# A change to a kernel

A Trainium2 kernel in raw Bass. Each change is traced through the code before it is run; then its result is given, and at the end why.

## The inputs

From the reference program:

~~~python
kernel_name = 'mk_gnn_preln_d1_gnn_r32_c5feb2'
_drawn_inputs = setup_inputs
def setup_inputs(seed: int=0):
    np.random.seed(seed)
    _w = jnp.asarray
    def _rec_inputs():
        import jax
        import jax.numpy as jnp
        _gk = jax.random.key(seed)
        x = -0.000202 + 1 * jax.random.normal(jax.random.fold_in(_gk, 1), (3125, 128), jnp.float32)
        src = jax.random.randint(jax.random.fold_in(_gk, 2), (50000,), 0, 3125, jnp.int32)
        dst = jax.random.randint(jax.random.fold_in(_gk, 3), (50000,), 0, 3125, jnp.int32)
        _o = jnp.argsort(dst, stable=True)
        src = src[_o]
        dst = dst[_o]
        edge_type_16 = jax.random.randint(jax.random.fold_in(_gk, 12), (50000,), 0, 16, jnp.int32)
        node_type_8 = jax.random.randint(jax.random.fold_in(_gk, 13), (3125,), 0, 8, jnp.int32)
        return (x, src, dst, edge_type_16, node_type_8)
    x, src, dst, edge_type_16, node_type_8 = _rec_inputs()
    def _L0_gnn_setup():
        import jax, jax.numpy as jnp
        import numpy as np
        N_NODES = 50000
        N_EDGES = 20000
        D = 128
        N_RELS = 16
        N_NTYPES = 8
        key = jax.random.key(seed)
        ks = jax.random.split(key, 9)
        return {'feats': jax.random.normal(ks[0], (N_NODES, D), dtype=jnp.float32), 'W_edge': jax.random.normal(ks[1], (N_RELS, D, D), dtype=jnp.float32) / np.sqrt(D), 'b_edge': jax.random.normal(ks[2], (N_RELS, D), dtype=jnp.float32) * 0.02, 'W_node': jax.random.normal(ks[3], (N_NTYPES, D, D), dtype=jnp.float32) / np.sqrt(D), 'b_node': jax.random.normal(ks[4], (N_NTYPES, D), dtype=jnp.float32) * 0.02, 'src': jax.random.randint(ks[5], (N_EDGES,), 0, N_NODES, dtype=jnp.int32), 'dst': jax.random.randint(ks[6], (N_EDGES,), 0, N_NODES, dtype=jnp.int32), 'ntypes': jax.random.randint(ks[7], (N_NODES,), 0, N_NTYPES, dtype=jnp.int32), 'etypes': jax.random.randint(ks[8], (N_EDGES,), 0, N_RELS, dtype=jnp.int32)}
    _L0_gnn_all = _L0_gnn_setup()
    _L0_gnn_in = {k: v for k, v in _L0_gnn_all.items() if k in ('W_edge', 'b_edge', 'W_node', 'b_node')}
    del _L0_gnn_all
    return {'x': x, 'src': src, 'dst': dst, 'edge_type_16': edge_type_16, 'node_type_8': node_type_8, 'L0_gnn_W_edge': _L0_gnn_in['W_edge'], 'L0_gnn_b_edge': _L0_gnn_in['b_edge'], 'L0_gnn_W_node': _L0_gnn_in['W_node'], 'L0_gnn_b_node': _L0_gnn_in['b_node']}
def setup_inputs(seed=0):
    import zlib
    import numpy as np
    out = dict(_drawn_inputs(seed))
    spreads = {}
    factors = {'L0_gnn_b_node': 7.548}
    for name, (base, spread) in spreads.items():
        noise = np.random.default_rng([zlib.crc32(name.encode()), seed]).standard_normal(out[name].shape)
        drawn = base * np.exp(spread * noise) if base else spread * noise
        out[name] = jnp.asarray(drawn.astype(out[name].dtype))
    for name, factor in factors.items():
        out[name] = (out[name] * factor).astype(out[name].dtype)
    return out
~~~

## The kernel

This version passes the check below. Parts that the changes do not touch are left out, as marked.

~~~python
import concourse.bass as bass
from concourse import mybir
from contextlib import ExitStack
F32, F16, I32 = mybir.dt.float32, mybir.dt.float16, mybir.dt.int32
ALU = mybir.AluOpType
ACT = mybir.ActivationFunctionType
AX = mybir.AxisListType
def gnn_layer(nc, x, src, dst, etype, ntype, w_edge, b_edge, w_node, b_node, out):
    N, D = x.shape
    E = src.shape[0]
    R = w_edge.shape[0]
    K = w_node.shape[0]
    P = 128
    NB = (N + P - 1) // P
    SEG = 8
    NLAST = N - (NB - 1) * P
    NT = (E + P - 1) // P
    NTF = E // P
    ELAST = E - NTF * P
    CH = (NT + P - 1) // P
    TC = CH * P
    PAIRS = (NT + 1) // 2
    W = 24
    W0 = 14
    RING = 4 * P
    PPB = 8
    LATE = 3
    NEAR = 2
    BODY = 4 * PPB
    ITERS = (PAIRS - LATE) // BODY
    assert PAIRS - LATE - ITERS * BODY == 1 and NB == 4 * ITERS + 1 and R * W <= 512
    AHEAD = 128
    TURN = 8
    H_SCALE = 4096.0
    MID = NB * P // 2
    assert MID <= 2048
    FETCH_PARTS = ((0, 9), (9, 17), (17, NB))
    assert 2 * (LATE + ITERS * BODY) <= NTF
    PADTYPE = 64
    PER = BODY + 2
    QUADS = (NT + 3) // 4
    WQ = 44
    CB = 7
    CA = 5
    CITERS = QUADS // (2 * CB)
    assert CITERS * 2 * CB == QUADS and 2 * QUADS == PAIRS and CB * WQ <= 512
    CN = NB * P + WQ
    RCW = NB * R * P // P
    h_table = nc.dram_tensor("h_table", (NB * P, 2 * D), F16, kind="Internal").ap()
    cnt_table = nc.dram_tensor("cnt_table", (NB, R, P), F32, kind="Internal").ap()
    rc_table = nc.dram_tensor("rc_table", (NB, R, P), F32, kind="Internal").ap()
    ctx = ExitStack()
    with ctx:
        def sb(name, shape, dt):
            return ctx.enter_context(nc.sbuf_tensor(name, shape, dt))
        def ps(name, shape, dt=F32):
            return ctx.enter_context(nc.psum_tensor(name, shape, dt))
        def sem(name):
            return ctx.enter_context(nc.semaphore(name))
# ... lines 60 to 65 left out
        MROWS = 3 * CH + 1
        meta_i = union_b[:, 0:MROWS * P].bitcast(I32).rearrange("p (c e) -> p c e", e=P)
        meta_f = union_b[:, MROWS * P:2 * MROWS * P].rearrange("p (c e) -> p c e", e=P)
        cnt_q = [union_b[0:R, 0:CN], union_a[0:R, 0:CN]]
# ... lines 70 to 76 left out
        vv = sb("vv", [P, 3, NB], F32)
        src_t = sb("src_t", [P, TC], I32)
        union_d = sb("union_d", [P, 3 * TC + QUADS], F32)
        dst_t = union_d[:, 0:TC]
# ... lines 81 to 83 left out
        rel = union_d[:, 2 * TC:3 * TC]
        seg = sb("seg", [P, TC], F32)
        relq = sb("relq", [P, 4 * QUADS], F16)
        et16 = sb("et16", [P, 4 * QUADS], F16)
        nviol = sb("nviol", [P, 2], F32)
        base_i = sb("base_i", [1, TC // 2], I32)
        ring_i = sb("ring_i", [1, TC // 2], I32)
        quad_i = sb("quad_i", [1, QUADS], I32)
        flag = sb("flag", [1, 1], I32)
        pair16 = sb("pair16", [P, PAIRS], F32)
        iota = sb("iota", [P, R * P + 1], F16)
        iota_w = iota[:, 0:R * W]
        iota1 = iota[:, 1:R * P + 1]
        id32 = sb("id32", [P, P], F32)
        id16 = sb("id16", [P, P], F16)
        ones = sb("ones", [P, P], F32)
        kcol = sb("kcol", [P, 1], F32)
        wmask = sb("wmask", [P, NB, K], F32)
        w_all = sb("w_all", [P, R + K, D], F32)
        bias = sb("bias", [P, D], F32)
        bsel = sb("bsel", [P, NB * P], F32)
        S = sb("S", [P, R, RING + W], F32)
        G = sb("G", [P, 2 * (BODY + LATE), 2 * D], F16)
        src_s = sb("src_s", [P, 2 * BODY], I32)
        seg_s = sb("seg_s", [P, 2 * BODY], F32)
        oh = sb("oh", [P, 4, 2, R * W], F16)
        union_c = sb("union_c", [P, 8 * CB * (R + WQ)], F16)
        tcnt = union_c[:, 0:8 * CB * R].rearrange("p (q t c) -> p q t c", q=2, t=R)
        ncnt = union_c[:, 8 * CB * R:].rearrange("p (q n c) -> p q n c", q=2, n=WQ)
        count_of = oh[:, :, :, :].rearrange("p o a c -> p (o a c)")[:, 0:WQ * 4 * CB].rearrange(
            "p (n c) -> p n c", n=WQ)
        assert NB * P <= 8 * CB * (R + WQ)
        fetch = union_c[:, 0:NB * P].rearrange("p (b e) -> p b e", e=P)
        src_row = sb("src_row", [P, 2, P], I32)
        src_r16 = sb("src_r16", [P, 2, P], F16)
        node_col = sb("node_col", [P, NB], F32)
        node_of = union_d.bitcast(F16)[:, 0:NB * P].rearrange("p (b e) -> p b e", e=P)
        dg = sb("dg", [P, 2, K, P], F16)
        hN = sb("hN", [P, 2, K, P], F32)
        viol = hN[:, :, :, :].rearrange("p q k n -> p (q k n)")
        bs = sb("bs", [64, 2, P], F32)
        os_ = sb("os", [P, 2, D], F32)
        nt_row = G[:, :, :].rearrange("p s d -> p (s d)").bitcast(I32)[:, 0:NB * P]
        goh = G[:, 8:8 + R * P // (2 * D), :].rearrange("p s d -> p (s d)")
        grc = sb("grc", [R, P], F32)
# ... lines 129 to 134 left out
        acc = [ps(f"acc{q}", [P, 512]) for q in range(4)]
        misc = ps("misc", [P, 512])
        node_ps = ps("node_ps", [P, K, P])
        out_ps = ps("out_ps", [P, P])
# ... lines 139 to 162 left out
        seg_ready = sem("seg_ready")
        viol_ready = sem("viol_ready")
        viol_sum = sem("viol_sum")
        flag_ready = sem("flag_ready")
        zeroed_s = sem("zeroed_s")
        mask_ready = sem("mask_ready")
        cvec = sem("cvec")
        c_oh = sem("c_oh")
        c_mm = sem("c_mm")
        c_out = sem("c_out")
        c_out_v = sem("c_out_v")
        rc_ready = sem("rc_ready")
        rc_stored = sem("rc_stored")
        issuing = sem("issuing")
        landed = [sem(f"landed{m}") for m in range(TURN)]
        staged = sem("staged")
        oh_ready = sem("oh_ready")
        pair_mm = sem("pair_mm")
        s_add = sem("s_add")
        rc_in = [sem("rc_in0"), sem("rc_in1")]
        scaled = sem("scaled")
        zeroed = sem("zeroed")
        dg_ready = sem("dg_ready")
        node_mm = sem("node_mm")
        hn_ready = sem("hn_ready")
        out_mm = sem("out_mm")
        fin = sem("fin")
        os_free = sem("os_free")
        row_in = [sem("row_in0"), sem("row_in1")]
        row_used = sem("row_used")
        count_set = sem("count_set")
        fetch_oh = sem("fetch_oh")
        fetch_mm = sem("fetch_mm")
        fetched = sem("fetched")
# ... lines 197 to 205 left out
        FLAG_MAX = 1 << 20
        def sp_load_rc(sp, b, p):
            sp.wait_ge(scaled, b + 1)
            sp.dma_start(rcb[:, p, :, :].rearrange("p t n -> p (t n)"),
                         rc_table[bass.ds(b, 1)].rearrange("o t n -> o (t n)").to_broadcast([P, R * P])
                         ).then_inc(rc_in[p], 16)
        def sp_load_row(sp, b, p):
            sp.wait_ge(row_used, b + 1)
            tile = 2 * (LATE + PPB * b + PPB - 1) + 1
            sp.dma_start(src_row[:, p, :],
                         src[bass.ds(tile * P, P)].rearrange("(o e) -> o e", o=1).to_broadcast([P, P])
                         ).then_inc(row_in[p], 16)
        def dve_fetch(dve, b, p, use, part):
            if part == 0:
                dve.wait_ge(row_in[p], (use + 1) * 16)
                nc.vector.tensor_scalar(src_r16[:, p, :], src_row[:, p, :], float(-MID), None,
                                        ALU.add).then_inc(row_used, 1)
                dve.wait_ge(fetch_mm, b + 1)
                dve.wait_ge(row_used, b + 3)
            first, end = FETCH_PARTS[part]
            nc.vector.tensor_tensor(fetch[:, first:end, :],
                                    src_r16[:, p:p + 1, :].to_broadcast([P, end - first, P]),
                                    node_of[:, first:end, :], ALU.is_equal).then_inc(fetch_oh, 1)
        def pe_fetch(pe, b, part):
            pe.wait_ge(fetch_oh, 3 * b + part + 1)
            if part == 0:
                pe.wait_ge(fetched, b + 1)
            for k in range(*FETCH_PARTS[part]):
                last = nc.tensor.matmul(misc[:, 0:2 * D], fetch[:, k, :], hh[:, k, :],
                                        start=(k == 0), stop=(k == NB - 1))
            if part == 2:
                last.then_inc(fetch_mm, 1)
        def act_fetch(act, b, g):
            act.wait_ge(fetch_mm, b + 2)
            nc.scalar.activation(G[:, 2 * (PPB * g + PPB - 1) + 1, :], misc[:, 0:2 * D],
                                 ACT.Copy).then_inc(fetched, 1)
        def sp_store(sp, b, p, use, rows=P):
            sp.wait_ge(fin, b + 3)
            sp.dma_start(out[bass.ds(b * P, rows), :], os_[0:rows, p, :]).then_inc(stored[p], 16)
            sp.wait_ge(stored[p], (use + 1) * 16)
            sp.sem_inc(os_free, 1)
        def act_node(act, b, p):
            act.wait_ge(node_mm, b + 1)
            for k in range(K):
                last = nc.scalar.activation(dg[:, p, k, :], id16[:, :], ACT.Copy,
                                            scale=wmask[:, bass.ds(b, 1), k])
            last.then_inc(dg_ready, 1)
        def act_node_out(act, b, p):
            act.wait_ge(node_mm, b + 3)
            act.wait_ge(out_mm, b + 1)
            nc.scalar.activation(bs[0:40, p, :], bsel[0:40, bass.ds(b * P, P)], ACT.Copy)
            nc.scalar.activation(hN[:, p, :, :], node_ps[:, :, :], ACT.Copy,
                                 scale=1.0 / H_SCALE).then_inc(hn_ready, 1)
        def act_zero(act, b, r):
            act.wait_ge(scaled, b + 3)
            nc.scalar.activation(S[:, :, r * P:(r + 1) * P], zeros3, ACT.Copy).then_inc(zeroed, 1)
        def pe_node(pe, b, p):
            pe.wait_ge(dg_ready, b + 1)
            pe.wait_ge(hn_ready, b + 1)
            for half in range(2):
                kk = slice(half * K // 2, (half + 1) * K // 2)
                for part in range(2):
                    last = nc.tensor.matmul(node_ps[:, kk, :],
                                            hh[:, bass.ds(b, 1), part * D:(part + 1) * D].rearrange("p o d -> p (o d)"),
                                            dg[:, p, kk, :], start=(part == 0), stop=(part == 1))
            last.then_inc(node_mm, 1)
        def pe_out_node(pe, b, p, into=None, rows=P):
            into = out_ps if into is None else into
            pe.wait_ge(hn_ready, b + 2)
            if into is out_ps:
                pe.wait_ge(fin, b + 2)
            for k in range(K):
                nc.tensor.matmul(into[0:rows, 0:D], hN[:, p, k, 0:rows], w_all[:, R + k, :],
                                 start=(k == 0), stop=False)
            nc.tensor.matmul(into[0:rows, 0:D], bs[0:40, p, 0:rows], bias[0:40, :], start=False, stop=False)
        def pe_out_edge(pe, b, p, half, into=None, rows=P):
            into = out_ps if into is None else into
            if half == 0:
                pe.wait_ge(scaled, b + 3)
            for t in range(half * R // 2, (half + 1) * R // 2):
                last = nc.tensor.matmul(into[0:rows, 0:D], Sn[:, p, t, 0:rows], w_all[:, t, :],
                                        start=False, stop=(t == R - 1))
            if half == 1:
                last.then_inc(out_mm, 1)
        def pe_out(pe, b, p):
            pe_out_node(pe, b, p)
            pe_out_edge(pe, b, p, 0)
            pe_out_edge(pe, b, p, 1)
        def dve_scale(dve, b, p, r, use, rows=P):
            dve.wait_ge(rc_in[p], (use + 1) * 16)
            dve.wait_ge(out_mm, b + 1)
            if rows == P:
                dve.wait_ge(zeroed, b + 1)
            nc.vector.tensor_tensor(Sn[:, p, :, 0:rows], S[:, :, r * P:r * P + rows], rcb[:, p, :, 0:rows],
                                    ALU.mult).then_inc(scaled, 1)
        def dve_finish(dve, b, p, result=None, rows=P):
            result = out_ps if result is None else result
            dve.wait_ge(out_mm, b + 3)
            dve.wait_ge(os_free, b + 1)
            nc.vector.scalar_tensor_tensor(os_[0:rows, p, :], result[0:rows, 0:D], 0.0,
                                           xs[0:rows, bass.ds(b, 1), :].rearrange("p o d -> p (o d)"),
                                           ALU.max, ALU.add).then_inc(fin, 1)
        def windows(row, c0, n, engine):
            got = []
            for v in range(0, n, 4):
                m = min(4, n - v)
                got += nc.values_load_multi_w_load_instructions(
                    row[0:1, bass.ds(c0 + v, m)], engines=[engine], min_val=0,
                    max_val=(RING - 1 if row is ring_i else N - 1),
                    skip_runtime_bounds_check_because="dst is a node; the path's test bounds it")[1]
            return got
        def slot_of(pair):
            return BODY + pair if pair < LATE else (pair - LATE) % BODY
        def is_fetched(pair, a):
            return a == 1 and pair != PAIRS - 1 and pair >= LATE and (pair - LATE) % PPB == PPB - 1
        def gathers_upto(pair, a):
            return 2 * pair + a - sum(is_fetched(p, 1) for p in range(pair))
        def wait_landed(engine, n):
            engine.wait_ge(landed[n % TURN], 16 * (n // TURN + 1))
        def gather(pool, slot, index, done):
            nc.gpsimd.indirect_dma_start(
                out=G[:, slot, :], out_offset=None, in_=h_table[:, :],
                in_offset=bass.IndirectOffsetOnAxis(ap=index, axis=0)).then_inc(done, 16)
        block = ctx.enter_context(nc.Block())
        @block.sync
        def _(sp):
            sp.wait_ge(xpad_set, 1)
            for c in range(5):
                full = min(5, NB - 1 - 5 * c)
                sp.dma_start(xs[:, 5 * c:5 * c + full, :],
                             x[5 * c * P:(5 * c + full) * P, :].rearrange("(b p) d -> p b d", p=P)
# ... lines 337 to 349 left out
            with sp.If(bad < 1):
# ... lines 351 to 361 left out
                def body(i, first):
                    for g in range(4):
                        if not (first and g < 2):
                            sp_load_row(sp, 4 * i + g, g % 2)
                        sp_load_rc(sp, 4 * i + g, g % 2)
                        if not (first and g < 2):
                            sp_store(sp, 4 * i + g - 2, g % 2, 2 * i + g // 2 - 1)
                body(0, True)
# ... lines 370 to 372 left out
                for b in (NB - 3, NB - 2, NB - 1):
                    sp_store(sp, b, b % 2, b // 2, NLAST if b == NB - 1 else P)
            with sp.Else():
                def one(b, p, use, rows=P):
                    sp.wait_ge(g_rc, b + 1)
                    sp.dma_start(rc_table[bass.ds(b, 1)].rearrange("o t n -> (o t) n"),
                                 grc[:, :]).then_inc(g_rcst, 16)
                    sp.wait_ge(g_rcst, (b + 1) * 16)
                    sp_load_rc(sp, b, p)
                    sp_store(sp, b, p, use, rows)
# ... lines 383 to 389 left out
        def _(pool):
# ... lines 391 to 393 left out
            nc.gpsimd.memset(bias[:, :], 0.0).then_inc(consts, 1)
            pool.wait_ge(consts, 1)
            nc.gpsimd.affine_select(out=id32[:, :], in_=id32[:, :], compare_op=ALU.not_equal, fill=1.0,
                                    base=0, pattern=[[-1, P]], channel_multiplier=1).then_inc(consts, 1)
            pool.wait_ge(consts, 3)
            nc.gpsimd.tensor_copy(id16[:, :], id32[:, :]).then_inc(consts, 1)
            with nc.allow_low_precision(reason="integers up to 2048 are exact in float16"):
                nc.gpsimd.iota(iota[:, :], pattern=[[1, R * P + 1]], base=0, channel_multiplier=0,
                               allow_small_or_imprecise_dtypes=True)
            nc.gpsimd.iota(pair16[:, :], pattern=[[16, PAIRS]], base=0, channel_multiplier=0,
                           allow_small_or_imprecise_dtypes=True).then_inc(consts, 1)
            pool.wait_ge(consts, 5)
            nc.gpsimd.iota(kcol[32:64, :], pattern=[[0, 1]], base=0, channel_multiplier=1,
                           allow_small_or_imprecise_dtypes=True).then_inc(consts, 1)
            pool.wait_ge(consts, 6)
            nc.gpsimd.iota(node_col[:, :], pattern=[[P, NB]], base=-MID, channel_multiplier=1,
                           allow_small_or_imprecise_dtypes=True)
            nc.gpsimd.memset(S[:, :, :], 0.0).then_inc(zeroed_s, 1)
            nc.gpsimd.memset(bsel[0:64, :], 0.0).then_inc(zeroed_s, 1)
            pool.wait_ge(src_ready, 1)
            pool.wait_ge(h_stored, 16 * 5)
            for j in range(LATE):
                for a in range(2):
                    gather(pool, 2 * (BODY + j) + a, src_t[:, 2 * j + a:2 * j + a + 1],
                           landed[2 * j + a])
            pool.wait_ge(flag_ready, 1)
            bad = pool.value_load(flag[0:1, 0:1], min_val=0, max_val=FLAG_MAX)
            pool.wait_ge(mask_ready, 1)
            with pool.If(bad < 1):
                for n in range(2 * LATE - NEAR):
                    wait_landed(pool, n)
                for pair in range(LATE, PAIRS):
                    u = (pair - LATE) % BODY
                    if u % PPB == 0:
                        pool.wait_ge(pair_mm, pair + min(PPB, PAIRS - pair + PPB - 1))
                    if u % (BODY // 2) == 0 and pair < PAIRS - 1:
                        pool.wait_ge(staged, (pair - LATE) // (BODY // 2) + 1)
                    for a in range(2):
                        if not is_fetched(pair, a):
                            n = gathers_upto(pair, a)
                            wait_landed(pool, n - NEAR)
                            pool.sem_inc(issuing, 1)
                            gather(pool, 2 * slot_of(pair) + a, src_s[:, 2 * u + a:2 * u + a + 1] if pair < PAIRS - 1 else
                                   src_t[:, 2 * pair + a:2 * pair + a + 1], landed[n % TURN])
            with pool.Else():
                for s in range(0, NB, SEG):
                    with pool.Fori(0, min(SEG, NB - s) * NT) as n:
                        pool.wait_ge(g_src, s * NT + n + 1)
                        pool.sem_inc(issuing, 1)
                        gather(pool, 0, src_s[:, 0:1], g_rows[s // SEG])
                        pool.wait_ge(g_rows[s // SEG], (n + 1) * 16)
        PARTS = [slice(0, 15), slice(15, NB)]
        @block.scalar
        def _(act):
            act.wait_ge(xpad_set, 1)
            nc.scalar.activation(vv[:, 1, :], vv[:, 1, :], ACT.Sqrt)
            row = 0
            for arr in (src, dst, etype):
                act.dma_start(meta_i[:, row:row + CH - 1, :],
# ... lines 453 to 467 left out
            def relu(c):
                act.wait_ge(rstd_ready, 1 if c < 3 else 2)
                for b in range(5 * c, 5 * c + 5):
                    last = nc.scalar.activation(hf[:, b, :], xs[:, b, :], ACT.Relu, scale=rstd[:, b:b + 1],
                                                bias=nmr[:, b:b + 1])
                last.then_inc(relu_done, 1)
            def high(c):
                act.wait_ge(relu_done, c + 1)
                nc.scalar.activation(hh[:, 5 * c:5 * c + 5, 0:D], hf[:, 5 * c:5 * c + 5, :],
                                     ACT.Copy).then_inc(hi_done, 1)
            def std(part):
                act.wait_ge(var_ready, part + 1)
                nc.scalar.activation(vv[:, 2, PARTS[part]], vv[:, 0, PARTS[part]], ACT.Sqrt).then_inc(std_ready, 1)
# ... lines 481 to 485 left out
            act.wait_ge(meta_tr, 2)
            nc.scalar.activation(dst_t[:, :], acc[1][:, :], ACT.Copy).then_inc(dst_out, 1)
            relu(3)
            high(2)
            high(3)
            nc.scalar.activation(src_t[:, :], acc[0][:, 0:TC], ACT.Copy).then_inc(src_ready, 1)
            act.wait_ge(meta_tr, 4)
            nc.scalar.activation(et_t[:, :], acc[2][:, :], ACT.Copy).then_inc(et_out, 1)
            nc.scalar.activation(et16[:, :], acc[2][:, 0:4 * QUADS], ACT.Copy).then_inc(et_out, 1)
            nc.scalar.activation(nt_t[:, :], misc[:, 0:NB], ACT.Copy).then_inc(et_out, 1)
            for s in (zeroed, hn_ready, fetched):
                act.sem_inc(s, 1)
            act.wait_ge(consts, 6)
            act.wait_ge(meta_tr, 4)
            act.wait_ge(h_ready, 5)
            nc.scalar.activation(count_of, iota_w[:, 0:WQ].unsqueeze(2).to_broadcast([P, WQ, 4 * CB]),
                                 ACT.Copy).then_inc(count_set, 1)
            for buf in cnt_q:
                nc.scalar.activation(buf, zcol[0:R, :].to_broadcast([R, CN]), ACT.Copy).then_inc(cnt_zeroed, 1)
            act.wait_ge(src_ready, 1)
            act.wait_ge(flag_ready, 1)
            bad = act.value_load(flag[0:1, 0:1], min_val=0, max_val=FLAG_MAX)
            with act.If(bad < 1):
                H = BODY // 2
                def stage(i, half):
                    c0 = 2 * LATE + 2 * BODY * i + 2 * H * half
                    nc.scalar.activation(src_s[:, 2 * H * half:2 * H * (half + 1)],
                                         src_t[:, bass.ds(c0, 2 * H)], ACT.Copy)
                    nc.scalar.activation(seg_s[:, 2 * H * half:2 * H * (half + 1)],
                                         seg[:, bass.ds(c0, 2 * H)], ACT.Copy).then_inc(staged, 1)
                act.wait_ge(seg_ready, 1)
                stage(0, 0)
                stage(0, 1)
                act.wait_ge(cnt_zeroed, 2)
                for i in range(CITERS):
                    for q in range(2):
                        batch = 2 * i + q
                        at = windows(quad_i, batch * CB, CA, mybir.EngineType.Activation)
                        act.wait_ge(c_mm, batch + 2)
                        for v in range(CA):
                            last = nc.scalar.activation(cnt_q[(q + v) % 2][:, bass.ds(at[v], WQ)],
                                                        acc[2 + q][0:R, v * WQ:(v + 1) * WQ], ACT.Copy)
                        last.then_inc(c_out, 1)
                act.wait_ge(mask_ready, 1)
                act_node(act, 0, 0)
                nc.scalar.activation(node_of, node_col[:, :].unsqueeze(2).to_broadcast([P, NB, P]),
                                     ACT.Copy).then_inc(count_set, 1)
                act.wait_ge(ind_ready, 1)
                def body(i, first):
                    for g in range(4):
                        b = 4 * i + g
                        act_node_out(act, b, g % 2)
                        if not (first and g == 0):
                            act_zero(act, b - 1, (g - 1) % 4)
                        act_node(act, b + 1, (g + 1) % 2)
                        act_fetch(act, b, g)
                        if g % 2 == 1:
                            act.wait_ge(pair_mm, BODY + LATE + BODY * i + (g + 1) * PPB)
                            stage(i + 1, g // 2)
                body(0, True)
                for i in range(1, ITERS):
                    body(i, False)
                act_node_out(act, NB - 1, 0)
            with act.Else():
                act.wait_ge(mask_ready, 1)
                def sweep(b):
                    with act.Fori(0, NT) as t:
                        n = b * NT + t
                        act.wait_ge(g_mm, n + 1)
                        nc.scalar.activation(src_s[:, 0:1], src_t[:, bass.ds(t, 1)],
                                             ACT.Copy).then_inc(g_src, 1)
                def one(b, p):
                    sweep(b)
                    act_node(act, b, p)
                    act.wait_ge(g_rc, b + 1)
                    act_node_out(act, b, p)
                    act_zero(act, b, p)
# ... lines 563 to 567 left out
        def _(pe):
            pe.wait_ge(consts, 3)
            pe.wait_ge(meta_cast, 1)
            for a in range(3):
                for c in range(CH):
                    last = nc.tensor.transpose(acc[a][:, c * P:(c + 1) * P], meta_f[:, a * CH + c, :], id32[:, :])
                last.then_inc(meta_tr, 1)
            nc.tensor.transpose(misc[:, 0:P], meta_f[:, 3 * CH, :], id32[:, :]).then_inc(meta_tr, 1)
            pe.wait_ge(dst_out, 1)
            nc.tensor.matmul(acc[3][:, 0:TC // 2], ones[0:1, :], dst_t[0:1, 0:TC:2],
                             start=True, stop=True).then_inc(base_bc, 1)
            pe.wait_ge(viol_ready, 1)
            pe.wait_ge(et_out, 3)
            nc.tensor.matmul(misc[0:1, 256:257], ones[:, 0:1], nviol[:, 1:2],
                             start=True, stop=True).then_inc(viol_sum, 1)
            pe.wait_ge(h_ready, 5)
# ... lines 584 to 586 left out
            pe.sem_inc(fetch_mm, 1)
            pe.sem_inc(pair_mm, BODY)
            for s in (c_mm, g_mm):
                pe.sem_inc(s, 1)
            pe.wait_ge(flag_ready, 1)
            bad = pe.value_load(flag[0:1, 0:1], min_val=0, max_val=FLAG_MAX)
            with pe.If(bad < 1):
                def count(i, first):
                    for q in range(2):
# ... lines 596 to 599 left out
                        for v in range(CB):
                            for a in range(4):
                                bank = acc[2 + q] if v < CA else acc[q]
                                last = nc.tensor.matmul(bank[0:R, v * WQ:(v + 1) * WQ],
                                                        tcnt[:, q, :, 4 * v + a], ncnt[:, q, :, 4 * v + a],
# ... lines 605 to 609 left out
                pe.wait_ge(w_in, 64)
                def sums(pair, bank, g_slot, o, added):
                    for a in range(2):
                        if not is_fetched(pair, a):
                            wait_landed(pe, gathers_upto(pair, a))
                    pe.wait_ge(oh_ready, pair + 1)
                    if not (isinstance(added, int) and added == 0):
                        pe.wait_ge(s_add, added)
                    window = acc[bank][:, 0:R * W].rearrange("p (t n) -> p t n", n=W)
                    for a, w in ((1, W), (0, W0)):
                        for part in range(2):
                            last = nc.tensor.matmul(window[:, :, 0:w],
                                                    G[:, 2 * g_slot + a, part * D:(part + 1) * D],
                                                    oh[:, o, a, 0:R * w].rearrange("p (t n) -> p t n", n=w),
                                                    start=(a == 1 and part == 0), stop=(a == 0 and part == 1))
                    last.then_inc(pair_mm, 1)
                pe.wait_ge(c_out_v, 2 * CITERS + 1)
                for j in range(LATE):
# ... lines 628 to 631 left out
                def body(i, first):
                    for u in range(BODY):
                        if u % PPB == PPB - 1:
                            pe.wait_ge(fetched, 4 * i + u // PPB + 2)
                        added = u if first else LATE + i * PER + (u - 3 if u >= 4 else u - 5)
                        pair = i * BODY + LATE + u
                        sums(pair, (u + LATE) % 4, slot_of(pair), u % 4, added)
                        g, v = u // PPB, u % PPB
                        before = not (first and g == 0)
                        if v == 0 and before:
                            pe_out_node(pe, 4 * i + g - 1, (g - 1) % 2)
                        if v == 2 and before:
                            pe_out_edge(pe, 4 * i + g - 1, (g - 1) % 2, 0)
                        if v == 3 and before:
                            pe_out_edge(pe, 4 * i + g - 1, (g - 1) % 2, 1)
                        if v in (4, 5, 6):
                            pe_fetch(pe, 4 * i + g, v - 4)
                        if v == 6:
                            pe_node(pe, 4 * i + g + 1, (g + 1) % 2)
# ... lines 651 to 662 left out
                def tile(s, n, first, last_tile):
                    pe.wait_ge(g_rows[s // SEG], (n - s * NT + 1) * 16)
                    pe.wait_ge(g_oh, n + 1)
                    for q in range(4):
                        for part in range(2):
                            nc.tensor.matmul(acc[q][:, :], G[:, 0, part * D:(part + 1) * D],
                                             goh[:, q * 512:(q + 1) * 512],
                                             start=first and part == 0, stop=last_tile and part == 1)
                    nc.tensor.matmul(misc[0:R, 0:P], gt[:, :], gn[:, :],
                                     start=first, stop=last_tile).then_inc(g_mm, 1)
                def one(s, b, p):
                    pe.wait_ge(g_blk, b + 1)
                    tile(s, b * NT, True, False)
                    with pe.Fori(1, NT - 1) as t:
                        tile(s, b * NT + t, False, False)
                    tile(s, b * NT + NT - 1, False, True)
                    pe_node(pe, b, p)
                    pe_out(pe, b, p)
# ... lines 681 to 686 left out
        def _(dve):
            steps = [0]
            def own(ins):
                ins.then_inc(vstep, 1)
                steps[0] += 1
            def settle():
                dve.wait_ge(vstep, steps[0])
# ... lines 694 to 699 left out
            def chunk(c):
                dve.wait_ge(x_in[c], 32 if c == 4 else 16)
                for b in range(5 * c, 5 * c + 5):
                    own(nc.vector.bn_stats(stats[:, b, :], xs[:, b, :]))
                settle()
                for b in range(5 * c, 5 * c + 5):
                    own(nc.vector.bn_aggr(mv[:, b, :], stats[:, b, :]))
            def variance(part):
                settle()
                nc.vector.tensor_scalar(vv[:, 0, PARTS[part]], mv[:, PARTS[part], 1], 1e-5, None,
                                        ALU.add).then_inc(var_ready, 1)
# ... lines 711 to 725 left out
            def split(c):
                bb = slice(5 * c, 5 * c + 5)
                dve.wait_ge(relu_done, c + 1)
                if c < 2:
                    own(nc.vector.tensor_copy(hh[:, bb, 0:D], hf[:, bb, :]))
                    settle()
                else:
                    dve.wait_ge(hi_done, c - 1)
                nc.vector.tensor_tensor(hh[:, bb, D:2 * D], hf[:, bb, :], hh[:, bb, 0:D],
                                        ALU.subtract).then_inc(h_ready, 1)
# ... lines 736 to 777 left out
            def in_range(cols, values, low, high):
                own(nc.vector.tensor_scalar(viol[:, cols], values, -0.5 * (low + high), 2.0 / (high - low + 1),
                                            ALU.add, ALU.mult))
# ... lines 781 to 789 left out
            dve.wait_ge(viol_sum, 1)
            nc.vector.tensor_copy(flag[:, :], misc[0:1, 256:257]).then_inc(flag_ready, 1)
            own(nc.vector.tensor_copy(base_i[:, :], dst_t[0:1, 0:TC:2]))
            own(nc.vector.tensor_copy(quad_i[:, :], dst_t[0:1, 0:4 * QUADS:4]))
# ... lines 794 to 815 left out
            def rc_of(rc, ind, count, steps_before, done):
                nc.vector.tensor_scalar(ind, count, 1.0, None, ALU.min).then_inc(cvec, 1)
                nc.vector.tensor_scalar(rc, count, 1.0, H_SCALE, ALU.max, ALU.mult).then_inc(cvec, 1)
                dve.wait_ge(cvec, steps_before + 2)
                nc.vector.reciprocal(rc, rc).then_inc(done, 1)
            with dve.If(bad < 1):
                DVE = mybir.EngineType.DVE
                def count_oh(batch, q):
                    c0 = batch * 4 * CB
                    for one_hots, column, n in ((tcnt, et16, R), (ncnt, relq, WQ)):
                        last = nc.vector.tensor_tensor(
                            one_hots[:, q, :, :],
                            column[:, bass.ds(c0, 4 * CB)].unsqueeze(1).to_broadcast([P, n, 4 * CB]),
                            count_of[:, 0:n, :], ALU.is_equal)
                    last.then_inc(c_oh, 1)
                def count_out(q, at):
                    for v in range(CA, CB):
                        last = nc.vector.tensor_copy(cnt_q[(q + v) % 2][:, bass.ds(at[v - CA], WQ)],
                                                     acc[q][0:R, v * WQ:(v + 1) * WQ])
                    last.then_inc(c_out_v, 1)
# ... lines 836 to 845 left out
                for q in range(2):
# ... lines 847 to 849 left out
                    count_out(q, at)
                def onehot(o, cols):
                    for a, width in ((0, R * W0), (1, R * W)):
                        last = nc.vector.tensor_scalar(oh[:, o, a, 0:width], iota_w[:, 0:width], cols[:, a:a + 1],
                                                       None, ALU.is_equal)
                    last.then_inc(oh_ready, 1)
                def add(pair, bank, at, adds):
                    dve.wait_ge(pair_mm, BODY + pair + 1)
                    dve.wait_ge(s_add, adds)
                    span = S[:, :, bass.ds(at, W)]
                    nc.vector.tensor_tensor(span, span,
                                            acc[bank][:, 0:R * W].rearrange("p (t n) -> p t n", n=W),
                                            ALU.add).then_inc(s_add, 1)
                dve.wait_ge(seg_ready, 1)
                dve.wait_ge(c_mm, 2 * CITERS + 1)
                onehot(1, seg[:, 0:2])
                onehot(2, seg[:, 2:4])
                onehot(3, seg[:, 4:6])
                at = windows(ring_i, 0, LATE, DVE)
                dve.wait_ge(staged, 1)
                for j in range(LATE):
                    onehot(j, seg_s[:, 2 * j:2 * j + 2])
                    add(j, j, at[j], j)
                dve.wait_ge(c_out, 2 * CITERS + 1)
                dve.wait_ge(c_out_v, 2 * CITERS + 1)
                dve.wait_ge(cnt_zeroed, 2)
                nc.vector.tensor_tensor(cnt[:, 0:NB * P], cnt[:, 0:NB * P], cnt_q[1][:, 0:NB * P],
                                        ALU.add).then_inc(cnt_ready, 1)
                dve.wait_ge(cnt_ready, 1)
                nc.vector.tensor_scalar(bsel[0:R, :], cnt[:, 0:NB * P], 1.0, None, ALU.min).then_inc(ind_ready, 1)
                dve.wait_ge(count_set, 2)
                dve.wait_ge(cnt_moved, 32)
                nc.vector.tensor_scalar(rc_w, rc_w, 1.0, H_SCALE, ALU.max, ALU.mult).then_inc(cvec, 1)
                dve.wait_ge(cvec, 1)
                nc.vector.reciprocal(rc_w, rc_w).then_inc(rc_ready, 1)
                def body(i, first):
                    n0 = LATE + i * PER
                    done = 0
                    for u in range(BODY):
                        pair = LATE + i * BODY + u
                        g, v = u // PPB, u % PPB
                        if u % 4 == 0:
                            at = windows(ring_i, LATE + i * BODY + u, 4, DVE)
                        if u == BODY // 2 - 3:
                            dve.wait_ge(staged, 2 * i + 2)
                        if u == BODY - 3:
                            dve.wait_ge(staged, 2 * i + 3)
                        w = (u + 3) % BODY
                        onehot(w % 4, seg_s[:, 2 * w:2 * w + 2])
                        if v in (1, 2, 3):
                            dve_fetch(dve, 4 * i + g, g % 2, 2 * i + g // 2, v - 1)
                        add(pair, (u + LATE) % 4, at[u % 4], n0 + done)
                        done += 1
                        if u == BODY - 1:
                            dve.wait_ge(zeroed, 4 * i + g + 1)
                            dve.wait_ge(s_add, n0 + done)
                            nc.vector.tensor_tensor(S[:, :, 0:W], S[:, :, 0:W], S[:, :, RING:RING + W],
                                                    ALU.add).then_inc(s_add, 1)
                            done += 1
                            dve.wait_ge(s_add, n0 + done)
                            nc.vector.memset(S[:, :, RING:RING + W], 0.0).then_inc(s_add, 1)
                            done += 1
                        if v == PPB - 1:
                            dve.wait_ge(s_add, n0 + done)
                            dve_scale(dve, 4 * i + g, g % 2, g, 2 * i + g // 2)
                        if v == 5 and not (first and g == 0):
                            dve_finish(dve, 4 * i + g - 1, (g - 1) % 2)
                    assert done == PER
                body(0, True)
                for i in range(1, ITERS):
                    body(i, False)
                at = windows(ring_i, PAIRS - 1, 1, DVE)
                add(PAIRS - 1, (PAIRS - 1) % 4, at[0], LATE + ITERS * PER)
                dve.wait_ge(s_add, LATE + ITERS * PER + 1)
                dve_scale(dve, NB - 1, 0, 0, (NB - 1) // 2, NLAST)
                dve_finish(dve, NB - 2, 1)
                dve_finish(dve, NB - 1, 0, misc, NLAST)
            with dve.Else():
                nc.vector.memset(bbase[:, 0:1], 0.0).then_inc(g_vec, 1)
                GV = 6
                def tile(b, t):
                    n = b * NT + t
                    v0 = 1 + b + n * GV
                    def done(k):
                        dve.wait_ge(g_vec, v0 + k)
                    dve.wait_ge(g_mm, n + 1)
                    done(0)
                    d, v, lo, hi, col = (gcol[:, k:k + 1] for k in range(5))
                    nc.vector.tensor_tensor(v, dst_t[:, bass.ds(t, 1)], bbase[:, 0:1],
                                            ALU.subtract).then_inc(g_vec, 1)
                    done(1)
                    nc.vector.tensor_scalar(lo, v, 0.0, None, ALU.is_ge).then_inc(g_vec, 1)
                    nc.vector.tensor_scalar(hi, v, float(P), None, ALU.is_lt).then_inc(g_vec, 1)
                    nc.vector.scalar_tensor_tensor(col, et_t[:, bass.ds(t, 1)], float(P), v,
                                                   ALU.mult, ALU.add).then_inc(g_vec, 1)
                    done(4)
# ... lines 946 to 950 left out
                    nc.vector.tensor_scalar(gn[:, :], iota_w[:, 0:P], v, None, ALU.is_equal)
                    nc.vector.tensor_scalar(gt[:, :], iota_w[:, 0:R], et_t[:, bass.ds(t, 1)], None,
                                            ALU.is_equal).then_inc(g_oh, 1)
                def one(b, p, use):
# ... lines 955 to 958 left out
                    for q in range(4):
                        nc.vector.tensor_copy(S[:, 4 * q:4 * q + 4, p * P:(p + 1) * P],
                                              acc[q][:, :].rearrange("p (t n) -> p t n", n=P)
                                              ).then_inc(s_add, 1)
                    rc_of(grc[:, :], bsel[0:R, bass.ds(b * P, P)], misc[0:R, 0:P], 2 * b, g_rc)
                    dve.wait_ge(s_add, 4 * b + 4)
                    nc.vector.tensor_scalar(bbase[:, 0:1], bbase[:, 0:1], float(P), None,
# ... lines 966 to 973 left out
_INS = ['x', 'src', 'dst', 'edge_type_16', 'node_type_8', 'L0_gnn_W_edge', 'L0_gnn_b_edge', 'L0_gnn_W_node',
        'L0_gnn_b_node']
def kernel(**inputs):
# ... lines 977 to 982 left out
    for name in _INS:
        a = _np.ascontiguousarray(inputs[name])
        arrays[f"in_{name}_dram"] = a
        args.append(nc.dram_tensor(f"in_{name}_dram", a.shape, _mybir.dt.from_np(a.dtype), kind="ExternalInput").ap())
    n, d = inputs['x'].shape
    args.append(nc.dram_tensor("out_0_dram", (n, d), _mybir.dt.float32, kind="ExternalOutput").ap())
# ... lines 989 to 992 left out
~~~

## The check

Each version is built for the chip and then run in the instruction-level simulator with its race detector on. The run must end, and the outputs must be finite and agree with the reference within bounds. A version can fail by a data race, a semaphore race, a deadlock, NaN or inf, wrong values, a read of memory that it has not written, or a refusal by the build. The simulator fills memory that was never written with NaN and refuses most reads of bytes that still belong to an earlier tile. The race detector takes semaphore waits and drains, with what follows from them, as order. Queue order serves between TensorE's matmuls and transposes, except in the row-tile case below; on another engine it does not order a compute instruction's write after an earlier compute instruction's read, whatever the distance. It also counts as data races, when nothing orders them, two engines on one PSUM bank and 32-partition quadrant, reads included; two matmuls from different row tiles of one tiling mode into one bank and quadrant; and two Pool instructions in which different Q7 cores both read or both write the same 16 partitions, the cores being counted from each operand's start partition. A wait on an engine's compute instruction covers its earlier compute instructions. Most reads of SBUF or PSUM bytes last written under another tensor's name are refused, padding included.

## Change 1, to the kernel above

~~~diff
--- before.py
+++ after.py
@@ -104,8 +104,7 @@
         bsel = sb("bsel", [P, NB * P], F32)
         S = sb("S", [P, R, RING + W], F32)
         G = sb("G", [P, 2 * (BODY + LATE), 2 * D], F16)
-        src_s = sb("src_s", [P, 2 * BODY], I32)
-        seg_s = sb("seg_s", [P, 2 * BODY], F32)
+        src_s = sb("src_s", [P, 1], I32)
         oh = sb("oh", [P, 4, 2, R * W], F16)
         union_c = sb("union_c", [P, 8 * CB * (R + WQ)], F16)
         tcnt = union_c[:, 0:8 * CB * R].rearrange("p (q t c) -> p q t c", q=2, t=R)
@@ -175,7 +174,6 @@
         rc_stored = sem("rc_stored")
         issuing = sem("issuing")
         landed = [sem(f"landed{m}") for m in range(TURN)]
-        staged = sem("staged")
         oh_ready = sem("oh_ready")
         pair_mm = sem("pair_mm")
         s_add = sem("s_add")
@@ -235,9 +233,9 @@
                                         start=(k == 0), stop=(k == NB - 1))
             if part == 2:
                 last.then_inc(fetch_mm, 1)
-        def act_fetch(act, b, g):
+        def act_fetch(act, b):
             act.wait_ge(fetch_mm, b + 2)
-            nc.scalar.activation(G[:, 2 * (PPB * g + PPB - 1) + 1, :], misc[:, 0:2 * D],
+            nc.scalar.activation(G[:, 2 * slot_of(LATE + PPB * b + PPB - 1) + 1, :], misc[:, 0:2 * D],
                                  ACT.Copy).then_inc(fetched, 1)
         def sp_store(sp, b, p, use, rows=P):
             sp.wait_ge(fin, b + 3)
@@ -315,7 +313,7 @@
                     skip_runtime_bounds_check_because="dst is a node; the path's test bounds it")[1]
             return got
         def slot_of(pair):
-            return BODY + pair if pair < LATE else (pair - LATE) % BODY
+            return (pair + BODY) % (BODY + LATE)
         def is_fetched(pair, a):
             return a == 1 and pair != PAIRS - 1 and pair >= LATE and (pair - LATE) % PPB == PPB - 1
         def gathers_upto(pair, a):
@@ -423,18 +421,14 @@
                 for n in range(2 * LATE - NEAR):
                     wait_landed(pool, n)
                 for pair in range(LATE, PAIRS):
-                    u = (pair - LATE) % BODY
-                    if u % PPB == 0:
-                        pool.wait_ge(pair_mm, pair + min(PPB, PAIRS - pair + PPB - 1))
-                    if u % (BODY // 2) == 0 and pair < PAIRS - 1:
-                        pool.wait_ge(staged, (pair - LATE) // (BODY // 2) + 1)
+                    if pair >= LATE + BODY:
+                        pool.wait_ge(pair_mm, pair - LATE + 1)
                     for a in range(2):
                         if not is_fetched(pair, a):
                             n = gathers_upto(pair, a)
                             wait_landed(pool, n - NEAR)
                             pool.sem_inc(issuing, 1)
-                            gather(pool, 2 * slot_of(pair) + a, src_s[:, 2 * u + a:2 * u + a + 1] if pair < PAIRS - 1 else
-                                   src_t[:, 2 * pair + a:2 * pair + a + 1], landed[n % TURN])
+                            gather(pool, 2 * slot_of(pair) + a, src_t[:, 2 * pair + a:2 * pair + a + 1], landed[n % TURN])
             with pool.Else():
                 for s in range(0, NB, SEG):
                     with pool.Fori(0, min(SEG, NB - s) * NT) as n:
@@ -506,16 +500,7 @@
             act.wait_ge(flag_ready, 1)
             bad = act.value_load(flag[0:1, 0:1], min_val=0, max_val=FLAG_MAX)
             with act.If(bad < 1):
-                H = BODY // 2
-                def stage(i, half):
-                    c0 = 2 * LATE + 2 * BODY * i + 2 * H * half
-                    nc.scalar.activation(src_s[:, 2 * H * half:2 * H * (half + 1)],
-                                         src_t[:, bass.ds(c0, 2 * H)], ACT.Copy)
-                    nc.scalar.activation(seg_s[:, 2 * H * half:2 * H * (half + 1)],
-                                         seg[:, bass.ds(c0, 2 * H)], ACT.Copy).then_inc(staged, 1)
                 act.wait_ge(seg_ready, 1)
-                stage(0, 0)
-                stage(0, 1)
                 act.wait_ge(cnt_zeroed, 2)
                 for i in range(CITERS):
                     for q in range(2):
@@ -538,10 +523,7 @@
                         if not (first and g == 0):
                             act_zero(act, b - 1, (g - 1) % 4)
                         act_node(act, b + 1, (g + 1) % 2)
-                        act_fetch(act, b, g)
-                        if g % 2 == 1:
-                            act.wait_ge(pair_mm, BODY + LATE + BODY * i + (g + 1) * PPB)
-                            stage(i + 1, g // 2)
+                        act_fetch(act, b)
                 body(0, True)
                 for i in range(1, ITERS):
                     body(i, False)
@@ -866,9 +848,9 @@
                 onehot(2, seg[:, 2:4])
                 onehot(3, seg[:, 4:6])
                 at = windows(ring_i, 0, LATE, DVE)
-                dve.wait_ge(staged, 1)
                 for j in range(LATE):
-                    onehot(j, seg_s[:, 2 * j:2 * j + 2])
+                    ahead = j + LATE
+                    onehot(j, seg[:, 2 * ahead:2 * ahead + 2])
                     add(j, j, at[j], j)
                 dve.wait_ge(c_out, 2 * CITERS + 1)
                 dve.wait_ge(c_out_v, 2 * CITERS + 1)
@@ -890,12 +872,8 @@
                         g, v = u // PPB, u % PPB
                         if u % 4 == 0:
                             at = windows(ring_i, LATE + i * BODY + u, 4, DVE)
-                        if u == BODY // 2 - 3:
-                            dve.wait_ge(staged, 2 * i + 2)
-                        if u == BODY - 3:
-                            dve.wait_ge(staged, 2 * i + 3)
-                        w = (u + 3) % BODY
-                        onehot(w % 4, seg_s[:, 2 * w:2 * w + 2])
+                        ahead = pair + 3
+                        onehot((u + 3) % 4, seg[:, 2 * ahead:2 * ahead + 2])
                         if v in (1, 2, 3):
                             dve_fetch(dve, 4 * i + g, g % 2, 2 * i + g // 2, v - 1)
                         add(pair, (u + LATE) % 4, at[u % 4], n0 + done)
~~~

### Trace

1. The hunks, in order.
 - Allocations: `src_s` shrinks from [P, 64] to [P, 1]; `seg_s` disappears.
 - Semaphores: `staged` disappears.
 - `act_fetch`: loses `g`, and writes G at `2 * slot_of(LATE + PPB * b + PPB - 1) + 1`.
 - `slot_of`: `(pair + BODY) % (BODY + LATE)`, a ring over G's pair slots.
 - Pool: the block wait on `pair_mm` and the `staged` wait go; one `pair_mm` wait per pair from pair 35; indices come from `src_t`.
 - ACT: `stage`, its calls and its `pair_mm` waits go.
 - DVE: three `staged` wait sites go; `onehot` reads `seg` at `2 * ahead`.

2. Constants: N=3125 gives NB=25; E=50000 gives NT=391; CH=4, TC=512, PAIRS=196, LATE=3, BODY=32, ITERS=6. G has 2*(32+3)=70 rows, so 35 pair slots. SBUF use only falls.

3. Slots of the ring. Pairs 0, 1, 2 give 32, 33, 34; pair 3 gives 0; pair 34 gives 31; pair 35 gives 67 % 35 = 32; pair 100 gives 132 % 35 = 27; pair 195 gives 227 % 35 = 17. The early gathers write `2 * (BODY + j) + a`, that is slots 32 to 34, which agrees with `slot_of`. The highest row is 2*34+1 = 69, inside 70.

4. Can a gather overwrite a slot still being read? Pair p reuses the slot of p-35. `pe.sem_inc(pair_mm, BODY)` starts the count at 32, and each `sums` adds one, so pair q finished means 33+q. Pair p-35 finished means p-2. The new wait is `pair_mm >= pair - LATE + 1`, also p-2. Pair 35 waits for 33, which pair 0 gives. Pair 100 waits for 98, which pair 65 gives. Pair 195 waits for 193, which pair 160 gives. Matmuls complete in program order by the Trainium skill's TensorE page, so the increment on the last matmul covers the pair's reads. The bound is exact, and sufficient.

5. Pairs 3 to 34 now carry no `pair_mm` wait and go to slots 0 to 31 for the first time. What was in them? `nt_row` views 3200 int32 of G, 6400 float16, rows 0 to 24. Its readers are in left-out lines. Pool still executes `pool.wait_ge(mask_ready, 1)` before the `If`, and the general path's gather into row 0 has that same wait on Pool. The old `pair_mm` wait at pair 3 asked only for 11, which PE's initial 32 met without any pair done. The old `staged >= 1` also brought `seg_ready`; no printed reader of `nt_row` depends on that extra order. ACT's first write into G comes after its own `mask_ready` wait.

6. The fetched rows now rotate, so ACT and the gathers share rows. For b=4 the pair is 3+32+7=42, slot 74 % 35 = 4, row 9. Its earlier tenant is pair 7, both halves gathered by DMA, since (7-3) % 8 = 4 is not a fetched place. Is pair 7 read before ACT writes? `act.wait_ge(fetch_mm, b + 2)` asks for 6; with the initial 1, that is block 4's fetch. `pe_fetch` part 2 of block 4 is issued at v=6 after the sums of pair 41, so pair 7's matmuls are complete. PE had waited for pair 7's gathers, so the DMA write is ordered too.

7. The opposite turn: row 9 is next gathered for pair 77 (109 % 35 = 4; (77-3) % 8 = 2, so a=1 is gathered). Pool waits for `pair_mm >= 75`, which is pair 42 done. PE waits at u % 8 == 7 for `fetched >= 4*i + u // PPB + 2`; for pair 42, i=1 and u=7, so 6, given by act_fetch(4) from an initial 1. ACT's write, PE's read and the new gather are therefore chained. The last fetch, b=23, is pair 194, slot 226 % 35 = 16, row 33; pair 195 has slot 17, so the two do not meet.

8. Does running ahead disturb `landed`? Gather n is issued after `wait_landed(pool, n - NEAR)`, so gather n-8 has landed before gather n increments the same semaphore. This meets the Trainium skill's DMA warning about two transfers in flight on one semaphore. At pair 3, n=6 waits for 4; 0 to 3 were waited for in the loop before.

9. Source indices. The old staged column 2u held `src_t` column 6+64i+2u, which is 2*pair for pair=3+32i+u. The new direct column is the same. `src_t` is written by ACT under its own name with `src_ready`, which Pool waits for before the first gather. No printed line writes it later. A one-column int32 slice is the operand form the early gathers use, and it takes the partitions from dim 0.

10. One-hot columns. In the first loop, j=0 reads `seg[:, 6:8]`, which `seg_s[:, 0:2]` held. In the body, pair 3 (u=0) reads ahead=6, columns 12:14; formerly w=3, staged column 6, seg column 12. Middle: i=2, u=30, pair 97, ahead=100, columns 200:202; formerly w=0 from the next stage, column 6+192+2=200 would be w=1, and (30+3) % 32 is indeed 1. End: pair 194, ahead=197, columns 394:396, under 512; the old last stage read columns up to 454, so these columns were already read.

11. Slot of `oh`: (u+3) % 4 equals ((u+3) % 32) % 4. At u=29 of i=5 pair 195 is built into slot 0. The slot overwritten at u was read by the pair before, whose `add` waited on `pair_mm`. The first writes follow `dve.wait_ge(c_mm, 2 * CITERS + 1)`, so the `count_of` view is no longer in use. `seg` reads follow DVE's own `seg_ready` wait.

12. Which orders leave ACT with the removed `pair_mm` waits? `act_zero` still waits on `scaled`, which DVE raises after the adds. `act_node_out` waits on `node_mm` and `out_mm`; `act_fetch` on `fetch_mm`; PE's next write of `misc` waits on `fetched`, and of `node_ps` on `hn_ready`. `seg_ready` and `cnt_zeroed` waits stay. Each remaining write has its own wait.

13. Deadlock: a gather waits only on a pair 35 earlier and on gathers two earlier; ACT and DVE lost waits and gained none. No cycle forms. In the general path ACT writes and Pool reads `src_s[:, 0:1]`, which [P, 1] holds. `slot_of` is bound before any block calls `act_fetch`.

14. PE's calls for the first three pairs and for pair 195 are left out. Pool puts pair 195 at slot 17 where it was slot 0; a literal there would disagree, but no printed line shows one, and the printed body passes `slot_of(pair)`.

15. Forecast: the riskiest new access is the DMA gather into a row that ACT filled 35 pairs before, and `pool.wait_ge(pair_mm, pair - LATE + 1)` closes it. The index changes are equalities. The expected result is a pass, with the left-out last pair and the `nt_row` readers as the remaining doubt.

Verdict before the run: it passes the check (chance of passing: 84 in 100).

### Result

The version passed the check. It also gave the right result on a Trainium2 chip.

## Why change 1 passed

A near version failed with a data race:

~~~text
RaceCondition: Single-core race (core 0)
WRITE(G) without proper synchronization with prior op WRITE(G) which is Activation instruction #183, but this WRITE is only synchronized with Activation instructions through #135. The current op is SDMA packets on SWDGE queue 0 (qPoolDynamic) engines 0,1,2,3,4,5,6,7,8,9,10,11,12,13,14,15 (#86 on engine 0).
Prior Instruction I-3176 : ACT Activation wait:S[fetch_mm]>=6 out=[dt.float16@G_set+3840:[[17920, 128], [1, 256]]] in=[dt.float32@misc_set:[[512, 128], [1, 256]], 0, 1, 0] func=ActivationFunctionType.Copy  update:S[fetched]++1
[cut]
~~~

From that version to this one:

~~~diff
--- before.py
+++ after.py
@@ -234,7 +234,7 @@
             if part == 2:
                 last.then_inc(fetch_mm, 1)
-        def act_fetch(act, b, g):
+        def act_fetch(act, b):
             act.wait_ge(fetch_mm, b + 2)
-            nc.scalar.activation(G[:, 2 * (PPB * g + PPB - 1) + 1, :], misc[:, 0:2 * D],
+            nc.scalar.activation(G[:, 2 * slot_of(LATE + PPB * b + PPB - 1) + 1, :], misc[:, 0:2 * D],
                                  ACT.Copy).then_inc(fetched, 1)
         def sp_store(sp, b, p, use, rows=P):
@@ -524,5 +524,5 @@
                             act_zero(act, b - 1, (g - 1) % 4)
                         act_node(act, b + 1, (g + 1) % 2)
-                        act_fetch(act, b, g)
+                        act_fetch(act, b)
                 body(0, True)
                 for i in range(1, ITERS):
~~~

The delicate place is ACT's write into G now that slots rotate over 35 pairs. `2 * slot_of(LATE + PPB * b + PPB - 1) + 1` sends block 4's fetch to pair 42, slot 4, row 9. PE reads that row only after `pe.wait_ge(fetched, 4 * i + u // PPB + 2)`. The next gather into it, for pair 77, waits with `pool.wait_ge(pair_mm, pair - LATE + 1)` for 75, which is pair 42 finished. So ACT's write, PE's read and the gather form one chain.

The near version kept `2 * (PPB * g + PPB - 1) + 1`, the old fixed rows. The message's prior write waits `fetch_mm` >= 6, which is b=4, and starts at element 3840, which is row 15, slot 7. In the ring that row belongs to pair 10 and then to pair 45. Pair 45's gather waits only for 43, pair 10 finished, which does not cover ACT's instruction #183, issued after pair 41's sums. The message does not name the gather's pair; pair 45 is likely, because pair 80's wait for 78 would come after PE's `fetched` wait at pair 42.

The deciding rule comes from the check and the message: two writes to the same bytes that are not both TensorE's matmuls or transposes need a chain of waits or drains. The passing run, and a chip run with the right result, agree.

The trace in hindsight. The forecast was right. Steps 6 and 7 decided it: row 9 for block 4, and the chain through `fetched` >= 6 and `pair_mm` >= 75. The near version breaks just that chain, and step 4's bound alone would not have caught it.

Step 10 is false in "formerly w=0 from the next stage": at u=30, w is (30+3) % 32 = 1, as the same sentence goes on to find; column 200 stands.

Steps 5 and 14 rested partly on left-out lines: the readers of `nt_row`, and PE's call for pair 195. The pass settles both for the check on these inputs.

To carry over. When a fixed buffer slot becomes a rotating one, check that every engine that writes the rotating slots uses the new slot formula, because the reuse wait is set by the reader of that same slot and may not cover a write that lands in another slot.
